# A change to a kernel

A Trainium2 kernel in raw Bass. Each change is traced through the code before it is run; then its result is given, and at the end why.

## The inputs

The reference program's inputs, by name, type and shape:

~~~text
L0_attn_x: float32 [4, 512, 128]
L0_attn_Wq: float32 [128, 128]
L0_attn_bq: float32 [128]
L0_attn_Wk: float32 [128, 128]
L0_attn_bk: float32 [128]
L0_attn_Wv: float32 [128, 128]
L0_attn_bv: float32 [128]
L0_ffn_W_enc: float32 [128, 256]
L0_ffn_b_enc: float32 [256]
L0_ffn_W_s2c: float32 [256, 64]
L0_ffn_b_s2c: float32 [64]
L0_ffn_Wr: float32 [64, 8]
L0_ffn_br: float32 [8]
L0_ffn_W1: float32 [8, 64, 128]
L0_ffn_b1: float32 [8, 128]
L0_ffn_W2: float32 [8, 128, 64]
L0_ffn_b2: float32 [8, 64]
L0_ffn_W_c2s: float32 [64, 256]
L0_ffn_b_c2s: float32 [256]
L0_ffn_W_dec: float32 [256, 128]
L0_ffn_b_dec: float32 [128]
L0_ffn_ln_g: float32 [128]
L0_ffn_ln_b: float32 [128]
~~~

## The kernel

This version passes the check below. Parts that the changes do not touch are left out, as marked.

~~~python
from contextlib import ExitStack
import concourse.bass as bass
from concourse import mybir
ALU = mybir.AluOpType
ACT = mybir.ActivationFunctionType
AX_X = mybir.AxisListType.X
F32 = mybir.dt.float32
BF16 = mybir.dt.bfloat16
U32 = mybir.dt.uint32
P = 128
EPS = 1e-5
WARM_UP = 6
# ... lines 13 to 18 left out
):
    B, S, D = x.shape
    H = W_enc.shape[1]
    M = W_s2c.shape[1]
    E = Wr.shape[1]
    EH = W1.shape[2]
    T = S // P
    TH = T // 2
    SH = S // 2
    HC = H // P
    assert D == P and EH == P and M == 64 and E == 8 and T * D == 512 and HC == 2
    SCALE = float(D) ** -0.5
    R_ENC, R_C2S, R_B1 = 0, HC, 2 * HC
    R_S2C = R_B1 + E
# ... lines 33 to 38 stand in the diff
            return ctx.enter_context(nc.sbuf_tensor(name, shape, dt))
        def psum(name, shape):
            return ctx.enter_context(nc.psum_tensor(name, shape, F32))
        def sem(name):
            return ctx.enter_context(nc.semaphore(name))
# ... lines 44 to 95 left out
        z_squares = sb("z_squares", [P, TH, D])
        z_square_sum = sb("z_square_sum", [P, TH])
        g_all = sb("g_all", [P, D])
# ... lines 99 to 114 stand in the diff
        spikes = sb("spikes", [P, 2, HC, S])
        cont = sb("cont", [P, 2, SH])
# ... lines 117 to 137 left out
        zn = sb("zn", [P, 2, T, D])
        LN_X, LN_ATT, LN_MID, LN_DEC, LN_Z = range(5)
        HALVES = [(0, TH), (TH, T)]
# ... lines 141 to 148 left out
        def parts_done(n, b, i):
            return sum(len(parts(n, k)) for k in range(b)) + i + 1
        stats = sb("stats", [P, 5, 2, T, 6])
        mean_var = sb("mean_var", [P, 5, 2, T, 2])
        eps_term = sb("eps_term", [P, 2, T])
        var_eps = sb("var_eps", [P, 5, 2, T])
# ... lines 155 to 157 left out
        warm = sb("warm", [P, 1])
        zeros = sb("zeros", [P, 4 * P], BF16)
# ... lines 160 to 167 stand in the diff
            return [(ps_a, 0, S)] if b else [(ps_o[:, 0], 0, SH), (ps_o[:, 1], SH, S)]
        def cont_bank(b):
# ... lines 170 to 175 stand in the diff
            return ps_c if b == 0 else ps_o
        HIDDEN_BANKS = [(ps_s, ps_c, ps_s, ps_c), (ps_s, ps_c, ps_o, ps_s), (ps_o, ps_s, ps_c, ps_o)]
# ... lines 178 to 182 left out
        def spikes2_bank(b, h, c):
            return (ps_s if b == B - 1 and c else ps_c)[:, h, c * SH:(c + 1) * SH]
        def token_halves(ap):
            return ap.rearrange("p (h s) -> p h s", h=2)
        def decoded_bank(b, t):
# ... lines 188 to 194 stand in the diff
        def c2s_done(b, c):
            return b + 1 + (c if b == B - 1 else 0)
        def scaled_bank(h):
            return ps_o[:, 1] if h else ps_a
# ... lines 199 to 206 left out
        d_w1 = sem("d_w1")
        d_w2 = sem("d_w2")
# ... lines 209 to 214 stand in the diff
        d_out = sem("d_out")
        g_zero = sem("g_zero")
# ... lines 217 to 222 stand in the diff
        g_rstd = [sem(f"g_rstd{n}") for n in range(5)]
        g_mean = sem("g_mean")
        g_out = sem("g_out")
# ... lines 226 to 239 left out
        pe_o = sem("pe_o")
# ... lines 241 to 252 left out
        a_wa = sem("a_wa")
        a_y = sem("a_y")
# ... lines 255 to 260 stand in the diff
        a_cont = sem("a_cont")
        a_e2 = sem("a_e2")
        a_moe = sem("a_moe")
        a_c2s = sem("a_c2s")
        a_dec_square = sem("a_dec_square")
# ... lines 266 to 276 left out
        v_stats = [sem(f"v_stats{n}") for n in range(5)]
        v_mv = [sem(f"v_mv{n}") for n in range(5)]
# ... lines 279 to 284 stand in the diff
        v_logit = sem("v_logit")
        v_top = sem("v_top")
# ... lines 287 to 290 left out
        v_gated = sem("v_gated")
        v_z1 = sem("v_z1")
# ... lines 293 to 299 left out
        def _(sp):
# ... lines 301 to 321 left out
            for half in range(2):
                sp.dma_start(w1[half * M:(half + 1) * M], W1.rearrange("e m h -> m e h")).then_inc(d_w1, 16)
            sp.dma_start(x_in[:, 2], x_dram[2]).then_inc(d_x[2][0], 16)
            for half in range(2):
                sp.dma_start(w_c2s[half * M:(half + 1) * M], W_c2s).then_inc(d_c2s, 16)
            sp.dma_start(g_all[:, :], ln_g.partition_broadcast(P)).then_inc(d_ln, 16)
            sp.dma_start(b_all[:, :], ln_b.partition_broadcast(P)).then_inc(d_ln, 16)
            sp.dma_start(x_in[:, 3], x_dram[3]).then_inc(d_x[3][0], 16)
            def store(b, i):
                t0, t1 = parts(LN_Z, b)[i]
                if b == 1:
# ... lines 333 to 340 stand in the diff
                    sp.wait_ge(pe_moe, b - 1)
                else:
                    sp.wait_ge(g_zero_rows, 4)
                sp.dma_start(gateT[0:E, b % 2], gates_dram[b].ap()).then_inc(d_gateT[b % 2], 16)
                for j, (e0, e1) in enumerate(FETCHES):
                    sp.dma_start(gate_all[:, b % 2, e0:e1],
# ... lines 347 to 352 left out
            sp.wait_ge(d_out, 16 * parts_done(LN_Z, B - 1, 1))
        @block.gpsimd
        def _(pool):
# ... lines 356 to 361 left out
                                    pattern=[[-1, P]], channel_multiplier=1).then_inc(g_const, 1)
            nc.gpsimd.affine_select(out=centre[:, :], in_=centre[:, :], compare_op=ALU.not_equal, fill=1.0 - 1.0 / P,
# ... lines 364 to 369 stand in the diff
                pool.wait_ge(v_veps[n], parts_done(n, b, i))
                nc.gpsimd.tensor_tensor(rstd[part], var_eps[part], minus_half[:, t0:t1], ALU.pow).then_inc(g_rstd[n], 1)
            def minus_means(b):
                pool.wait_ge(g_rstd[LN_Z], b + 1)
                pool.wait_ge(v_mean, 1)
                nc.gpsimd.tensor_tensor(mean_rstd[:, b % 2], minus_mean[:, b % 2], rstd[:, LN_Z, b % 2],
# ... lines 376 to 382 stand in the diff
            nc.gpsimd.memset(ones_bf[:, :], 1.0).then_inc(g_ones, 1)
            for h in range(2):
                inverse_std(LN_X, 1, h)
            pool.wait_ge(d_s2c, 16)
            nc.gpsimd.tensor_scalar(w_s2c[:, :, :], w_s2c_raw[:, :, :], 0.5, None, ALU.mult).then_inc(g_s2c, 1)
# ... lines 388 to 399 left out
            for m in (1, 2):
                for h in range(2):
                    inverse_std(LN_ATT, m, h)
                    inverse_std(LN_MID, m, h)
            pool.wait_ge(v_wdec, 8)
            pool.wait_ge(v_bdec, 1)
            pool.wait_ge(d_ln, 32)
# ... lines 407 to 412 stand in the diff
            nc.gpsimd.tensor_tensor(b_z_rest[:, :], b_z[:, :], b_z_hi[:, :], ALU.subtract).then_inc(g_bz, 1)
# ... lines 414 to 419 left out
            nc.gpsimd.tensor_copy(b_z_stack[32:33], b_z_mid[32:33]).then_inc(g_bz, 1)
# ... lines 421 to 431 stand in the diff
            inverse_std(LN_Z, 1, 0)
            minus_means(1)
            z_add(1)
            inverse_std(LN_DEC, 2, 0)
            inverse_std(LN_Z, 2, 0)
            inverse_std(LN_DEC, B - 1, 0)
# ... lines 438 to 441 left out
        def _(act):
            def w_out():
                act.wait_ge(pe_wqk, 1)
                act.wait_ge(d_qk_bias, 32)
                for i in range(2):
                    nc.scalar.activation(w_qkT[:, i], ps_c[:, 0, i * D:(i + 1) * D], ACT.Identity,
                                         bias=b_qk[:, i:i + 1], scale=float(P)).then_inc(a_wqk, 1)
            def w_a_out():
                act.wait_ge(pe_wa, 1)
                nc.scalar.activation(w_a[:, :], ps_c[:, 1, 0:D], ACT.Identity, scale=SCALE / P ** 2).then_inc(a_wa, 1)
            def xnT_out(b, halves=(0, 1)):
                for i, (bank, s0, s1) in enumerate(xnT_halves(b)):
                    if i not in halves:
                        continue
                    act.wait_ge(pe_xnT, b + i + (b > 0) + 1)
                    if b == 0:
                        act.wait_ge(g_ones, 1)
                    nc.scalar.activation(xnT[:, b % 2, s0:s1], bank[:, s0:s1], ACT.Identity,
                                         bias=ones[:, 0:1]).then_inc(a_xnT, 1)
# ... lines 461 to 483 stand in the diff
                nc.scalar.activation(hT[:, b % 2], ps_a[:, :], ACT.Identity).then_inc(a_hT, 1)
            def spike(b, c):
                act.wait_ge(pe_enc, HC * b + c + 1)
                nc.scalar.activation(spikes[:, b % 2, c], enc_bank(b, c), ACT.Tanh,
                                     bias=bias_half[:, c:c + 1], scale=0.5).then_inc(a_enc, 1)
            def cont_out(b):
                act.wait_ge(pe_cont, b + 1)
                if b == 0:
                    act.wait_ge(v_bcont, 1)
                nc.scalar.activation(cont[:, b % 2], cont_bank(b)[:, 0:SH], ACT.Identity, bias=b_cont[:, :]).then_inc(a_cont, 1)
            def second_exp(b):
                act.wait_ge(v_diff, b + 1)
                nc.scalar.activation(e2[:, b % 2], top_diff[:, b % 2], ACT.Exp).then_inc(a_e2, 1)
            def gate_out(b):
                act.wait_ge(v_gate_blocks, b + 1)
                act.dma_start(gates_dram[b].ap().rearrange("e (t j r) -> j (e t) r", t=T, r=32),
                              gate_blocks[:, b % 2]).then_inc(d_gate_out[b], 16)
            def moe_out(b):
                act.wait_ge(pe_moe, b + 1)
                nc.scalar.activation(moeT[:, b % 2], ps_t[:, 0:SH], ACT.Identity).then_inc(a_moe, 1)
            def spike2(b, c):
                act.wait_ge(pe_c2s, c2s_done(b, c))
                nc.scalar.activation(spikes2[:, b % 2, c].rearrange("p (h s) -> p h s", h=2),
                                     ps_c[:, :, c * SH:(c + 1) * SH], ACT.Tanh,
                                     bias=bias_half[:, HC + c:HC + c + 1], scale=0.5).then_inc(a_c2s, 1)
# ... lines 509 to 513 left out
            def dec_square(b, i):
                if b >= 2:
                    act.wait_ge(pe_dec, parts_done(LN_DEC, b, i))
                else:
                    act.wait_ge(v_z1, parts_done(LN_DEC, b, i))
                for t in range(*parts(LN_DEC, b)[i]):
                    nc.scalar.activation(dec_squares[:, b % 2, t], decoded(b, t), ACT.Square,
                                         accum_out=dec_square_sum[:, b % 2, t:t + 1]).then_inc(a_dec_square, 1)
# ... lines 522 to 569 left out
            spike(0, 1)
            xnT_out(2)
            attn_squares(1, 1)
            y_out(2)
            cont_out(0)
            exps(2, 0)
# ... lines 576 to 617 stand in the diff
            for c in range(HC):
                spike2(1, c)
            spike(3, 0)
            spike(3, 1)
            gate_out(2)
            cont_out(3)
# ... lines 624 to 640 left out
        def _(pe):
# ... lines 642 to 673 left out
            def project_y(b):
                if b == 0:
                    pe.wait_ge(a_wa, 1)
                for i, (bank, s0, s1) in enumerate(y_halves(b)):
                    pe.wait_ge(a_xnT, b + i + (b > 0) + 1)
                    nc.tensor.matmul(bank[:, s0:s1], w_a[:, :], xnT[:, b % 2, s0:s1],
                                     start=True, stop=True).then_inc(pe_y, 1)
            def project_v(b):
                if b == 0:
                    pe.wait_ge(v_wv, 3)
                    pe.wait_ge(a_y, 2)
                else:
                    pe.wait_ge(a_y, b + 2)
                for t in range(T):
                    mm = nc.tensor.matmul((ps_a if b else ps_o[:, 1])[:, t * P:(t + 1) * P],
                                          xnT[:, b % 2, t * P:(t + 1) * P], wv[:, :], start=True, stop=True)
                mm.then_inc(pe_v, 1)
            def scores(b, t):
# ... lines 692 to 699 left out
                if b == B - 1 and t < 2:
                    pe.wait_ge(v_gated, 6)
                elif T * b + t >= 2:
                    pe.wait_ge(a_exp, T * b + t - 1)
                nc.tensor.matmul(ps_s[:, t % 2], yT[:, b % 2, t * P:(t + 1) * P], xnT[:, b % 2],
                                 start=True, stop=True).then_inc(pe_s, 1)
            def turn_probs(b, t):
                pe.wait_ge(a_exp, T * b + t + 1)
                if T * b + t >= 1:
# ... lines 709 to 716 stand in the diff
                mm.then_inc(pe_pT, 1)
            def attend(b, t):
                pe.wait_ge(a_pT, T * b + t + 1)
                if t == 0:
# ... lines 721 to 733 stand in the diff
                    pe.wait_ge(a_v, b + 2)
# ... lines 735 to 742 stand in the diff
            def encode(b, c):
                pe.wait_ge(a_hT, b + 1)
                if c == 0:
                    if b == 0:
# ... lines 747 to 754 stand in the diff
                                 start=True, stop=True).then_inc(pe_enc, 1)
            def to_cont(b):
                if b == 0:
                    pe.wait_ge(a_pT, 2 * T)
                elif b == 1:
                    pe.wait_ge(a_v, B)
                else:
                    pe.wait_ge(a_hT, B)
                for c in range(HC):
                    pe.wait_ge(a_enc, HC * b + c + 1)
                    for h in range(2):
                        mm = nc.tensor.matmul(cont_bank(b)[h * M:(h + 1) * M, 0:SH], w_s2c[:, c],
# ... lines 767 to 769 left out
            def route(b):
                pe.wait_ge(a_cont, b + 1)
                if b == 0:
                    pe.wait_ge(d_router, 48)
                for u in range(TH):
                    for h in range(2):
                        half = slice(h * M, (h + 1) * M)
                        mm = nc.tensor.matmul(logit_banks(b)[:, h, u * E:(u + 1) * E],
                                              cont[half, b % 2, u * P:(u + 1) * P], w_r[half, :], start=True, stop=True)
                mm.then_inc(pe_logit, 1)
            def hidden_pair(b, p):
# ... lines 781 to 787 stand in the diff
                    if p >= 2:
                        pe.wait_ge(v_gated, E * b + 2 * (p - 1))
                elif b == 2:
                    if p == 0:
                        pe.wait_ge(v_gated, E + 6)
                    elif p == 1:
                        pe.wait_ge(a_c2s, HC * b)
                        pe.wait_ge(v_z1, parts_done(LN_DEC, 1, 1))
                        pe.wait_ge(a_dec_square, T * b)
                    elif p == 2:
                        pe.wait_ge(v_logit, B)
                    else:
                        pe.wait_ge(v_gated, E * b + 2)
                elif p == 2:
                    pe.wait_ge(a_c2s, HC * b)
                else:
                    pe.wait_ge(v_gated, {0: E * 2 + 6, 1: E * 3, 3: E * 3 + 2}[p])
                for e in range(2 * p, 2 * p + 2):
                    for h in range(2):
                        half = slice(h * M, (h + 1) * M)
                        mm = nc.tensor.matmul(hidden_banks(b, e)[:, h], w1[half, e], cont[half, b % 2],
                                              start=True, stop=True)
                mm.then_inc(pe_h, 1)
            def expert_biases(b):
                pe.wait_ge(d_gateT[b % 2], 16 * (b // 2 + 1))
# ... lines 813 to 820 stand in the diff
                else:
                    pe.wait_ge(a_moe, b)
                for h in range(2):
                    nc.tensor.matmul(ps_t[h * M:(h + 1) * M, 0:SH], b2_plus[:, :], gateT[:, b % 2, h * SH:(h + 1) * SH],
                                     start=True, stop=False)
            def expert_out(b, e):
                pe.wait_ge(v_gated, E * b + e + 1)
                for h in range(2):
                    mm = nc.tensor.matmul(ps_t[h * M:(h + 1) * M, 0:SH], w2[:, e], gated[:, e, h * SH:(h + 1) * SH],
                                          start=False, stop=(e == E - 1))
                if e == E - 1:
                    mm.then_inc(pe_moe, 1)
            def to_spikes(b):
                pe.wait_ge(a_moe, b + 1)
                if b == 0:
                    pe.wait_ge(d_c2s, 32)
                for c in range(HC):
                    for h in range(2):
                        half = slice(h * M, (h + 1) * M)
                        mm = nc.tensor.matmul(spikes2_bank(b, h, c), w_c2s[half, c * P:(c + 1) * P],
                                              moeT[half, b % 2], start=True, stop=True)
                    if b == B - 1 or c == HC - 1:
                        mm.then_inc(pe_c2s, 1)
# ... lines 844 to 847 left out
            def decode_part(b, i):
                t0, t1 = parts(LN_DEC, b)[i]
                decode_bias(b, t0, t1)
                for c in range(HC):
                    pe.wait_ge(a_c2s, HC * b + HC * i + c + 1)
                    for t in range(t0, t1):
                        mm = nc.tensor.matmul(decoded(b, t), spikes2[:, b % 2, c, t * P:(t + 1) * P], w_dec[:, c],
                                              start=False, stop=(c == HC - 1 and t == t1 - 1))
                mm.then_inc(pe_dec, 1)
            def decode_scaled(h):
                b = B - 1
                t0, t1 = HALVES[h]
                if h == 0:
                    pe.wait_ge(g_bz, 7)
                    pe.wait_ge(v_z1, parts_done(LN_DEC, b - 1, 0))
                bank = scaled_bank(h)
                nc.tensor.matmul(bank[:, t0 * P:t1 * P].rearrange("p (t d) -> p t d", d=D), ones_bf[:, :],
                                 b_z_stack[:, :].unsqueeze(1).to_broadcast([P, t1 - t0, D]), start=True, stop=False)
                for t in range(t0, t1):
                    for c in range(HC):
                        mm = nc.tensor.matmul(bank[:, t * P:(t + 1) * P], spikes2[:, b % 2, c, t * P:(t + 1) * P],
                                              w_z[:, c], start=False, stop=(c == HC - 1 and t == t1 - 1))
                mm.then_inc(pe_scaled, 1)
            def decode(b, t):
                if b == 0 and t == 0:
# ... lines 873 to 880 stand in the diff
                        decode_bias(b, t0, t1)
                for c in range(HC):
                    mm = nc.tensor.matmul(decoded(b, t), spikes2[:, b % 2, c, t * P:(t + 1) * P], w_dec[:, c],
                                          start=False, stop=(last and c == HC - 1))
                if last:
                    mm.then_inc(pe_dec, 1)
# ... lines 887 to 931 left out
            for e in range(E):
                mm = nc.tensor.matmul(ps_c[0:E, 1, 0:M], b1_diag[:, e], w2[:, e], start=(e == 0), stop=(e == E - 1))
# ... lines 934 to 944 left out
            route(0)
            scores(2, 1)
            project_v(2)
            pe.wait_ge(v_wdec, 8)
            pe.wait_ge(v_logit, 1)
# ... lines 950 to 1004 stand in the diff
            expert_out(1, 6)
            expert_out(1, 7)
            route(2)
            hidden_pair(2, 0)
            to_spikes(1)
# ... lines 1010 to 1044 left out
        def _(dve):
# ... lines 1046 to 1056 left out
            def normed(n, b, i, source, result, done):
                t0, t1 = parts(n, b)[i]
                dve.wait_ge(g_rstd[n], parts_done(n, b, i))
                for t in range(t0, t1):
                    nc.vector.tensor_scalar(result(t), source(t), mean_var[:, n, b % 2, t, 0:1], inv(n, b, t),
                                            ALU.subtract, ALU.mult).then_inc(done, 1)
            def inv(n, b, t):
                return rstd[:, n, b % 2, t:t + 1]
# ... lines 1065 to 1067 left out
            def x_norm(b):
                for i in range(len(parts(LN_X, b))):
                    normed(LN_X, b, i, lambda t: x_in[:, b, t], lambda t: xn[:, b % 2, t], v_xn)
            def row_max(b, t):
                dve.wait_ge(pe_s, T * b + t + 1)
# ... lines 1073 to 1096 stand in the diff
                if b == 0:
                    dve.wait_ge(d_router, 48)
                nc.vector.tensor_tensor(logits[:, i].rearrange("p (r u) e -> p r u e", r=2),
                                        logit_banks(b)[:, :, 0:2 * E].rearrange("p r (u e) -> p r u e", u=2),
                                        br_all[:, :].unsqueeze(1).unsqueeze(1).to_broadcast([P, 2, 2, E]),
                                        ALU.add).then_inc(v_logit, 1)
                dve.wait_ge(v_logit, b + 1)
# ... lines 1104 to 1112 left out
            def router_weights(b):
# ... lines 1114 to 1143 left out
            def router_gates(b):
                router_weights(b)
                router_blocks(b)
            def gate_hidden(b, e):
                pair = (0, 2, 1, 3)[e // 2] if b == 2 else e // 2
                dve.wait_ge(pe_h, E // 2 * b + pair + 1)
                dve.wait_ge(d_gate_in[b % 2][FETCH_OF[e]], 16 * (b // 2 + 1))
                if e == 0 and b >= 1:
                    dve.wait_ge(pe_moe, b)
                nc.vector.scalar_tensor_tensor(token_halves(gated[:, e]), hidden_banks(b, e), b1_minus[:, e:e + 1],
                                               token_halves(gate_all[:, b % 2, e]),
                                               ALU.max, ALU.mult).then_inc(v_gated, 1)
            def dec_scale(b, i):
                t0, t1 = parts(LN_DEC, b)[i]
                if b >= 2:
                    dve.wait_ge(a_dec_square, T * b + t1)
                else:
                    dve.wait_ge(pe_dec, parts_done(LN_DEC, b, i))
                if b == 0:
                    dve.wait_ge(d_ln, 32)
                nc.vector.tensor_tensor(z1[:, b % 2, t0:t1],
                                        decoded_bank(b, t0)[:, t0 * P:t1 * P].rearrange("p (t d) -> p t d", d=D),
                                        g_all[:, :].unsqueeze(1).to_broadcast([P, t1 - t0, D]),
                                        ALU.mult).then_inc(v_z1, 1)
# ... lines 1168 to 1203 left out
            def z_last_var():
                dve.wait_ge(a_z_square, TH)
                nc.vector.tensor_scalar(var_eps[:, LN_Z, (B - 1) % 2, 0:TH], z_square_sum[:, :], 1.0 / D, EPS,
                                        ALU.mult, ALU.add).then_inc(v_veps[LN_Z], 1)
            def z_means(b, i):
                t0, t1 = parts(LN_Z, b)[i]
                nc.vector.tensor_scalar(minus_mean[:, b % 2, t0:t1], mean_var[:, LN_Z, b % 2, t0:t1, 0], -1.0, None,
                                        ALU.mult).then_inc(v_mean, 1)
            def z_centre(b):
                for t in range(T):
                    nc.vector.tensor_scalar(zn[:, b % 2, t], z[:, b % 2, t], mean_var[:, LN_Z, b % 2, t, 0:1], None,
                                            ALU.subtract).then_inc(v_zn, 1)
            def z_add(b, i):
                dve.wait_ge(g_rstd[LN_Z], parts_done(LN_Z, b, i))
# ... lines 1218 to 1224 stand in the diff
            x_stats(0, 1)
            x_norm(0)
# ... lines 1227 to 1231 left out
            nc.vector.tensor_scalar(wv[:, :], ps_s[:, 1, 0:D], wv_mean[:, 0:1], None, ALU.subtract).then_inc(v_wv, 1)
# ... lines 1233 to 1304 left out
            mid_stats(2, 1)
            gate_hidden(0, 4)
            gate_hidden(0, 5)
            mid_norm(2, 1)
            gate_hidden(0, 6)
# ... lines 1310 to 1315 stand in the diff
            nc.vector.tensor_tensor(b_dec_rest[:, :], b_dec_sum[:, :], b_dec_hi[:, :], ALU.subtract).then_inc(v_bdec, 1)
            dve.wait_ge(v_bdec, 3)
            nc.vector.tensor_copy(b_dec_mid[:, :], b_dec_rest[:, :]).then_inc(v_bdec, 1)
            dve.wait_ge(v_bdec, 4)
            nc.vector.tensor_copy(b_dec_stack[0:1], b_dec_hi[0:1]).then_inc(v_bdec, 1)
# ... lines 1321 to 1341 stand in the diff
            mid_norm(3, 1)
            gate_hidden(1, 6)
            gate_hidden(1, 7)
# ... lines 1345 to 1405 left out
~~~

## The check

Each version is built for the chip and then run in the instruction-level simulator with its race detector on. The run must end, and the outputs must be finite and agree with the reference within bounds. A version can fail by a data race, a semaphore race, a deadlock, NaN or inf, wrong values, a read of memory that it has not written, or a refusal by the build. The simulator fills memory that was never written with NaN and refuses most reads of bytes that still belong to an earlier tile.

## Change 1, to the kernel above

~~~diff
--- before.py
+++ after.py
@@ -33,6 +33,7 @@
     ROWS = R_S2C + 1
     x_dram = x.rearrange("b (p t) d -> b p t d", t=T)
     out_dram = out.rearrange("b (p t) d -> b p t d", t=T)
+    v_dram = nc.dram_tensor("v_last", [P, T * (D + 1)], F32)
     gates_dram = [nc.dram_tensor(f"gates{b}", [E, S], F32) for b in range(B)]
     with ExitStack() as ctx:
         def sb(name, shape, dt=F32):
@@ -99,16 +100,19 @@
         b_all = sb("b_all", [P, D])
         x_in = sb("x_in", [P, B, T, D])
         x_mid = sb("x_mid", [P, B, T, D])
-        x_out = sb("x_out", [P, B, T, D])
         xn = sb("xn", [P, 2, T, D])
         xnT = sb("xnT", [P, 2, S])
         yT = sb("yT", [P, 2, S])
-        v = sb("v", [P, 2, T, D])
+        v = sb("v", [P, 2, T, D + 1])
         neg_max = sb("neg_max", [P, 2, T])
         prob_sum = sb("prob_sum", [P, 2, T])
         probs = sb("probs", [P, 2, T, S])
         probsT = sb("probsT", [P, 2, T, T, P])
+        blocks = probsT[:, (B - 1) % 2].rearrange("p t a (b r) -> p (t a) b r", r=32)
+        v_all = sb("v_all", [P, T, T, D + 1])
+        att = sb("att", [P, T, D + 1])
         squares = sb("squares", [P, 2, T, D])
+        mid_square_sum = sb("mid_square_sum", [P, T])
         square_sum = sb("square_sum", [P, 2, T])
         hn = sb("hn", [P, 2, T, D])
         hT = sb("hT", [P, 2, S])
@@ -160,8 +164,8 @@
         ps_s = psum("ps_s", [P, 2, S])
         ps_t = psum("ps_t", [P, S])
         ps_a = psum("ps_a", [P, S])
-        ps_o = psum("ps_o", [P, 2, S])
-        ps_c = psum("ps_c", [P, 2, S])
+        ps_oc = psum("ps_oc", [P, 4, S])
+        ps_o, ps_c = ps_oc[:, 0:2], ps_oc[:, 2:4]
         def xnT_halves(b):
             return [(ps_a, 0, S)] if b else [(ps_a, 0, SH), (ps_t, SH, S)]
         def y_halves(b):
@@ -170,6 +174,8 @@
             return ps_a if b else ps_t
         def attn_out(t):
             return ps_o[:, t // TH, t % TH * P:(t % TH + 1) * P]
+        def attended(b, t):
+            return att[:, t, 0:D] if b == B - 1 else attn_out(t)
         def enc_bank(b, c):
             return (ps_c if b == 0 else ps_o)[:, c]
         def logit_banks(b):
@@ -188,7 +194,7 @@
             if b == B - 1:
                 return ps_o[:, 0] if t >= TH else ps_t
             if b != 1:
-                return ps_a
+                return ps_a if b else ps_t
             return ps_t if t < TH else ps_c[:, 0]
         def decoded(b, t):
             return decoded_bank(b, t)[:, t * P:(t + 1) * P]
@@ -209,6 +215,8 @@
         d_c2s = sem("d_c2s")
         d_dec = sem("d_dec")
         d_ln = sem("d_ln")
+        d_v_out = sem("d_v_out")
+        d_v_all = sem("d_v_all")
         d_gateT = [sem(f"d_gateT{i}") for i in range(2)]
         d_gate_out = [sem(f"d_gate_out{b}") for b in range(B)]
         d_gate_in = [[sem(f"d_gate_in{i}{j}") for j in range(len(FETCHES))] for i in range(2)]
@@ -217,6 +225,7 @@
         g_const = sem("g_const")
         g_centre = sem("g_centre")
         g_ones = sem("g_ones")
+        g_v_ones = sem("g_v_ones")
         g_s2c = sem("g_s2c")
         g_zero_rows = sem("g_zero_rows")
         g_warm = sem("g_warm")
@@ -255,6 +264,8 @@
         a_v = sem("a_v")
         a_exp = sem("a_exp")
         a_pT = sem("a_pT")
+        a_att = sem("a_att")
+        a_mid_square = sem("a_mid_square")
         a_square = sem("a_square")
         a_hT = sem("a_hT")
         a_enc = sem("a_enc")
@@ -279,6 +290,7 @@
         v_veps = [sem(f"v_veps{n}") for n in range(5)]
         v_xn = sem("v_xn")
         v_max = sem("v_max")
+        v_blocks = sem("v_blocks")
         v_epst = sem("v_epst")
         v_mid = sem("v_mid")
         v_hn = sem("v_hn")
@@ -333,8 +345,16 @@
                     sp.wait_ge(g_out, 1)
                 else:
                     sp.wait_ge(v_out, T * (b // 2) + t1 + (T if b == B - 1 else 0))
-                sp.dma_start(out_dram[b, :, t0:t1], x_out[:, b, t0:t1]).then_inc(d_out, 16)
+                sp.dma_start(out_dram[b, :, t0:t1], x_in[:, b, t0:t1]).then_inc(d_out, 16)
             for b in range(B):
+                if b == 1:
+                    sp.wait_ge(g_v_ones, 1)
+                    sp.wait_ge(a_v, B)
+                    sp.dma_start(v_dram.ap(), v[:, (B - 1) % 2].rearrange("p t d -> p (t d)")).then_inc(d_v_out, 16)
+                    sp.wait_ge(d_v_out, 16)
+                    for i in range(T):
+                        sp.dma_start(v_all[32 * i:32 * (i + 1)].rearrange("a j t d -> a j (t d)"),
+                                     v_dram.ap().rearrange("(j a) x -> a j x", j=T)).then_inc(d_v_all, 16)
                 sp.wait_ge(d_gate_out[b], 16)
                 if b >= 2:
                     sp.wait_ge(v_gated, E * (b - 1))
@@ -364,6 +384,7 @@
                                     base=0, pattern=[[-1, P]], channel_multiplier=1).then_inc(g_centre, 1)
             nc.gpsimd.memset(inv_row[:, :], 1.0 / P).then_inc(g_centre, 1)
             nc.gpsimd.memset(ones[:, :], 1.0).then_inc(g_ones, 1)
+            nc.gpsimd.memset(v[:, (B - 1) % 2, :, D:D + 1], 1.0).then_inc(g_v_ones, 1)
             def inverse_std(n, b, i):
                 t0, t1 = parts(n, b)[i]
                 part = (slice(None), n, b % 2, slice(t0, t1))
@@ -376,7 +397,7 @@
                                         ALU.mult).then_inc(g_mean, 1)
             def z_add(b):
                 pool.wait_ge(a_zn, T)
-                nc.gpsimd.tensor_tensor(x_out[:, b], zn[:, b % 2], x_mid[:, b], ALU.add).then_inc(g_out, 1)
+                nc.gpsimd.tensor_tensor(x_in[:, b], zn[:, b % 2], x_mid[:, b], ALU.add).then_inc(g_out, 1)
             pool.wait_ge(g_const, 1)
             for h in range(2):
                 inverse_std(LN_X, 0, h)
@@ -407,6 +428,11 @@
             nc.gpsimd.tensor_tensor(w_scaled[:, :, :], w_dec[:, :, :],
                                     g_all[:, :].unsqueeze(1).to_broadcast([P, HC, D]), ALU.mult).then_inc(g_scaled, 1)
             nc.gpsimd.tensor_tensor(b_scaled[:, :], b_dec_sum[:, :], g_all[:, :], ALU.mult).then_inc(g_scaled, 1)
+            inverse_std(LN_ATT, 3, 0)
+            inverse_std(LN_ATT, 3, 1)
+            inverse_std(LN_MID, 3, 0)
+            inverse_std(LN_DEC, 0, 0)
+            inverse_std(LN_MID, 3, 1)
             pool.wait_ge(v_scaled, 2 * (HC + 2) + HC + 2)
             nc.gpsimd.tensor_copy(b_z_hi[:, :], b_z[:, :]).then_inc(g_bz, 1)
             pool.wait_ge(g_bz, 1)
@@ -421,11 +447,6 @@
             pool.wait_ge(g_bz, 6)
             nc.gpsimd.tensor_tensor(b_z_stack[64:65], b_z_rest[64:65], b_z_mid[64:65], ALU.subtract).then_inc(g_bz, 1)
             pool.wait_ge(g_bz, 7)
-            inverse_std(LN_ATT, 3, 0)
-            inverse_std(LN_MID, 3, 0)
-            inverse_std(LN_ATT, 3, 1)
-            inverse_std(LN_DEC, 0, 0)
-            inverse_std(LN_MID, 3, 1)
             inverse_std(LN_Z, 0, 0)
             inverse_std(LN_DEC, 1, 0)
             inverse_std(LN_DEC, 1, 1)
@@ -461,23 +482,41 @@
             def y_out(b):
                 for i, (bank, s0, s1) in enumerate(y_halves(b)):
                     act.wait_ge(pe_y, b + i + (b > 0) + 1)
-                    nc.scalar.activation(yT[:, b % 2, s0:s1], bank[:, s0:s1], ACT.Identity).then_inc(a_y, 1)
+                    if b < B - 1:
+                        nc.scalar.activation(yT[:, b % 2, s0:s1], bank[:, s0:s1], ACT.Identity).then_inc(a_y, 1)
+                    else:
+                        nc.scalar.activation(yT[:, b % 2].rearrange("d (t i r) -> d i t r", t=T, i=T),
+                                             bank[:, :].rearrange("d (i t r) -> d i t r", i=T, t=T),
+                                             ACT.Identity).then_inc(a_y, 1)
             def values_out(b):
                 act.wait_ge(pe_v, b + 1)
-                nc.scalar.activation(v[:, b % 2], (ps_a[:, :] if b else ps_o[:, 1]).rearrange("p (t d) -> p t d", t=T),
+                nc.scalar.activation(v[:, b % 2, :, 0:D], (ps_a[:, :] if b else ps_o[:, 1]).rearrange("p (t d) -> p t d", t=T),
                                      ACT.Identity).then_inc(a_v, 1)
             def exps(b, t):
                 act.wait_ge(v_max, T * b + t + 1)
                 nc.scalar.activation(probs[:, b % 2, t], ps_s[:, t % 2], ACT.Exp, bias=neg_max[:, b % 2, t:t + 1],
-                                     accum_out=prob_sum[:, b % 2, t:t + 1]).then_inc(a_exp, 1)
+                                     accum_out=prob_sum[:, b % 2, t:t + 1] if b < B - 1 else None).then_inc(a_exp, 1)
             def pT_out(b, t):
                 act.wait_ge(pe_pT, T * b + t + 1)
                 nc.scalar.activation(probsT[:, b % 2, t], ps_t[:, :].rearrange("p (k q) -> p k q", k=T),
                                      ACT.Identity).then_inc(a_pT, 1)
+            def att_out():
+                act.wait_ge(pe_o, 2 * B - 1)
+                nc.scalar.activation(att[:, :, :], ps_oc[:, :, 0:D + 1], ACT.Identity).then_inc(a_att, 1)
+            def mid_square(h):
+                b = B - 1
+                act.wait_ge(v_mid, T * b + TH * (h + 1))
+                for t in range(TH * h, TH * (h + 1)):
+                    nc.scalar.activation(squares[:, b % 2, t], x_mid[:, b, t], ACT.Square, scale=-1.0,
+                                         bias=mean_var[:, LN_X, b % 2, t, 0:1],
+                                         accum_out=mid_square_sum[:, t:t + 1]).then_inc(a_mid_square, 1)
             def attn_squares(b, h):
-                act.wait_ge(pe_o, 2 * b + h + 1)
+                if b < B - 1:
+                    act.wait_ge(pe_o, 2 * b + h + 1)
+                else:
+                    act.wait_ge(a_att, 1)
                 for t in range(TH * h, TH * (h + 1)):
-                    nc.scalar.activation(squares[:, b % 2, t], attn_out(t), ACT.Square,
+                    nc.scalar.activation(squares[:, b % 2, t], attended(b, t), ACT.Square,
                                          accum_out=square_sum[:, b % 2, t:t + 1]).then_inc(a_square, 1)
             def hT_out(b):
                 act.wait_ge(pe_hT, b + 1)
@@ -576,42 +615,41 @@
             second_exp(0)
             exps(2, 1)
             values_out(2)
-            for b in range(2):
-                n, m = b + 1, b + 2
-                more = m + 1 < B
-                if not more:
-                    for c in range(HC):
-                        spike2(b - 1, c)
-                pT_out(m, 0)
-                if not more:
-                    second_exp(b)
-                exps(m, 2)
-                pT_out(m, 1)
-                hT_out(n)
-                gate_out(b)
-                exps(m, 3)
-                pT_out(m, 2)
-                attn_squares(m, 0)
-                if more:
-                    xnT_out(m + 1)
-                pT_out(m, 3)
-                if more:
-                    y_out(m + 1)
-                attn_squares(m, 1)
-                if more:
-                    values_out(m + 1)
-                else:
-                    dec_square(b - 1, 0)
-                spike(n, 0)
-                spike(n, 1)
-                if more:
-                    exps(m + 1, 0)
-                    exps(m + 1, 1)
-                else:
-                    hT_out(3)
-                if more:
-                    moe_out(b)
-                    cont_out(n)
+            pT_out(2, 0)
+            exps(2, 2)
+            pT_out(2, 1)
+            hT_out(1)
+            gate_out(0)
+            exps(2, 3)
+            pT_out(2, 2)
+            attn_squares(2, 0)
+            xnT_out(3)
+            pT_out(2, 3)
+            y_out(3)
+            attn_squares(2, 1)
+            values_out(3)
+            spike(1, 0)
+            spike(1, 1)
+            exps(3, 0)
+            exps(3, 1)
+            cont_out(1)
+            moe_out(0)
+            second_exp(1)
+            spike2(0, 0)
+            exps(3, 2)
+            spike2(0, 1)
+            exps(3, 3)
+            gate_out(1)
+            hT_out(2)
+            dec_square(0, 0)
+            att_out()
+            attn_squares(3, 0)
+            attn_squares(3, 1)
+            mid_square(0)
+            mid_square(1)
+            spike(2, 0)
+            spike(2, 1)
+            hT_out(3)
             cont_out(2)
             moe_out(1)
             second_exp(2)
@@ -709,8 +747,6 @@
                     pe.wait_ge(a_pT, T * b + t)
                 if t == 0 and b == 2:
                     pe.wait_ge(a_cont, 1)
-                if t == 0 and b == B - 1:
-                    pe.wait_ge(a_moe, 1)
                 for k in range(T):
                     mm = nc.tensor.transpose(ps_t[:, k * P:(k + 1) * P], probs[:, b % 2, t, k * P:(k + 1) * P],
                                              ident[:, :])
@@ -721,13 +757,24 @@
                     pe.wait_ge(a_v, b + 1)
                 if b >= 1 and t % TH == 0:
                     pe.wait_ge(v_mid, T * (b - 1) + t + TH)
-                if b == B - 1 and t == 0:
-                    pe.wait_ge(v_logit, B - 2)
                 for k in range(T):
-                    mm = nc.tensor.matmul(attn_out(t), probsT[:, b % 2, t, k], v[:, b % 2, k],
+                    mm = nc.tensor.matmul(attn_out(t), probsT[:, b % 2, t, k], v[:, b % 2, k, 0:D],
                                           start=(k == 0), stop=(k == T - 1))
                 if t % TH == TH - 1:
                     mm.then_inc(pe_o, 1)
+            def attend_last():
+                pe.wait_ge(v_blocks, T)
+                pe.wait_ge(d_v_all, 16 * T)
+                pe.wait_ge(v_mid, T * (B - 1))
+                pe.wait_ge(v_logit, 2)
+                pe.wait_ge(a_c2s, HC)
+                pe.wait_ge(v_gated, E)
+                for j in range(S // 32):
+                    for i in range(T):
+                        rows = slice(32 * i, 32 * (i + 1))
+                        mm = nc.tensor.matmul(ps_oc[:, i, 0:D + 1], blocks[rows, j].rearrange("p t r -> p (t r)"),
+                                              v_all[rows, j % T, j // T], start=(j == 0), stop=(j == S // 32 - 1))
+                mm.then_inc(pe_o, 1)
             def turn_h(b):
                 pe.wait_ge(v_hn, T * (b + 1))
                 if b < 2:
@@ -735,8 +782,7 @@
                 elif b == 2:
                     pe.wait_ge(a_cont, b)
                 else:
-                    pe.wait_ge(v_z1, 1)
-                    pe.wait_ge(a_dec_square, T)
+                    pe.wait_ge(a_hT, 3)
                 for t in range(T):
                     mm = nc.tensor.transpose(ps_a[:, t * P:(t + 1) * P], hn[:, b % 2, t], ident[:, :])
                 mm.then_inc(pe_hT, 1)
@@ -747,8 +793,10 @@
                         pe.wait_ge(d_enc, 16)
                         pe.wait_ge(v_bias, 1)
                         pe.wait_ge(v_b2, 1)
-                    elif b < B - 1:
+                    elif b == 1:
                         pe.wait_ge(v_mid, T * (b + 2))
+                    elif b == 2:
+                        pe.wait_ge(a_att, 1)
                     else:
                         pe.wait_ge(v_logit, B - 1)
                 nc.tensor.matmul(enc_bank(b, c), w_enc[:, c * P:(c + 1) * P], hT[:, b % 2],
@@ -781,7 +829,11 @@
                 if b == 0 and p == 0:
                     pe.wait_ge(d_w1, 32)
                 if b < 2:
+                    if b == 1:
+                        pe.wait_ge(a_exp, T * B)
                     if p == 1:
+                        if b == 1:
+                            pe.wait_ge(a_att, 1)
                         pe.wait_ge(v_bdec, 1)
                         pe.wait_ge(v_logit, b + 1)
                         pe.wait_ge(a_c2s, HC * b)
@@ -813,8 +865,11 @@
                 if b == 0:
                     pe.wait_ge(v_b2, 1)
                     pe.wait_ge(d_w2, 32)
-                if b + 2 < B:
-                    pe.wait_ge(a_pT, T * (b + 3))
+                if b == 0:
+                    pe.wait_ge(a_pT, T * 3)
+                elif b == 1:
+                    pe.wait_ge(v_z1, 1)
+                    pe.wait_ge(a_dec_square, T)
                 elif b == 2:
                     pe.wait_ge(v_z1, parts_done(LN_DEC, 1, 0))
                     pe.wait_ge(a_dec_square, T + TH)
@@ -873,8 +928,6 @@
                     pe.wait_ge(v_bdec, 7)
                 if t == 0:
                     pe.wait_ge(a_c2s, HC * (b + 1))
-                if b == 0 and t == 0:
-                    pe.wait_ge(a_hT, 3)
                 last = any(t == t1 - 1 for _, t1 in parts(LN_DEC, b))
                 for t0, t1 in parts(LN_DEC, b):
                     if t == t0:
@@ -950,55 +1003,54 @@
             for c in range(HC):
                 mm = nc.tensor.matmul(ps_c[:, 0, 0:D], ones[:, :], w_dec[:, c], start=(c == 0), stop=(c == HC - 1))
             mm.then_inc(pe_bdec, 1)
-            for b in range(2):
-                n, m = b + 1, b + 2
-                more = m + 1 < B
-                if not more:
-                    turn_h(n)
-                turn_probs(m, 0)
-                scores(m, 2)
-                attend(m, 0)
-                turn_probs(m, 1)
-                if more:
-                    turn_h(n)
-                scores(m, 3)
-                attend(m, 1)
-                turn_probs(m, 2)
-                if more:
-                    turn_x(m + 1)
-                else:
-                    decode(b - 1, 0)
-                    decode(b - 1, 1)
-                attend(m, 2)
-                turn_probs(m, 3)
-                if more:
-                    project_y(m + 1)
-                else:
-                    decode(b - 1, 2)
-                    decode(b - 1, 3)
-                attend(m, 3)
-                if more:
-                    project_v(m + 1)
-                hidden_pair(b, 0)
-                hidden_pair(b, 1)
-                expert_biases(b)
-                for e in range(4):
-                    expert_out(b, e)
-                hidden_pair(b, 2)
-                hidden_pair(b, 3)
-                encode(n, 0)
-                encode(n, 1)
-                if more:
-                    scores(m + 1, 0)
-                    scores(m + 1, 1)
-                else:
-                    turn_h(3)
-                if more:
-                    for e in range(4, E):
-                        expert_out(b, e)
-                    to_cont(n)
-                    to_spikes(b)
-                    route(n)
+            turn_probs(2, 0)
+            scores(2, 2)
+            attend(2, 0)
+            turn_probs(2, 1)
+            turn_h(1)
+            scores(2, 3)
+            attend(2, 1)
+            turn_probs(2, 2)
+            turn_x(3)
+            attend(2, 2)
+            turn_probs(2, 3)
+            project_y(3)
+            attend(2, 3)
+            project_v(3)
+            hidden_pair(0, 0)
+            hidden_pair(0, 1)
+            expert_biases(0)
+            for e in range(4):
+                expert_out(0, e)
+            hidden_pair(0, 2)
+            hidden_pair(0, 3)
+            encode(1, 0)
+            encode(1, 1)
+            scores(3, 0)
+            scores(3, 1)
+            to_cont(1)
+            expert_out(0, 4)
+            expert_out(0, 5)
+            route(1)
+            expert_out(0, 6)
+            expert_out(0, 7)
+            scores(3, 2)
+            to_spikes(0)
+            scores(3, 3)
+            turn_h(2)
+            for t in range(T):
+                decode(0, t)
+            attend_last()
+            hidden_pair(1, 0)
+            hidden_pair(1, 1)
+            expert_biases(1)
+            for e in range(4):
+                expert_out(1, e)
+            hidden_pair(1, 2)
+            hidden_pair(1, 3)
+            encode(2, 0)
+            encode(2, 1)
+            turn_h(3)
             expert_out(1, 4)
             expert_out(1, 5)
             to_cont(2)
@@ -1073,24 +1125,44 @@
                 nc.vector.tensor_reduce(neg_max[:, b % 2, t:t + 1], ps_s[:, t % 2], AX_X, ALU.max,
                                         negate=True).then_inc(v_max, 1)
             def attn_var(b, h):
-                dve.wait_ge(a_exp, T * b + TH * (h + 1))
                 part = slice(TH * h, TH * (h + 1))
-                nc.vector.scalar_tensor_tensor(eps_term[:, b % 2, part], prob_sum[:, b % 2, part], EPS,
-                                               prob_sum[:, b % 2, part], ALU.mult, ALU.mult).then_inc(v_epst, 1)
+                if b < B - 1:
+                    dve.wait_ge(a_exp, T * b + TH * (h + 1))
+                    sums = prob_sum[:, b % 2, part]
+                else:
+                    dve.wait_ge(a_att, 1)
+                    sums = att[:, part, D]
+                nc.vector.scalar_tensor_tensor(eps_term[:, b % 2, part], sums, EPS, sums,
+                                               ALU.mult, ALU.mult).then_inc(v_epst, 1)
                 dve.wait_ge(v_epst, 2 * b + h + 1)
                 dve.wait_ge(a_square, T * b + TH * (h + 1))
                 nc.vector.scalar_tensor_tensor(var_eps[:, LN_ATT, b % 2, part], square_sum[:, b % 2, part], 1.0 / D,
                                                eps_term[:, b % 2, part], ALU.mult,
                                                ALU.add).then_inc(v_veps[LN_ATT], 1)
-            def mid_stats(b, h):
+            def turn_blocks(t):
+                dve.wait_ge(a_exp, T * (B - 1) + t + 1)
+                dve.wait_ge(pe_o, 4)
+                nc.vector.transpose(blocks[:, :, t], probs[:, (B - 1) % 2, t]).then_inc(v_blocks, 1)
+            def mid_add(b, h):
                 dve.wait_ge(g_rstd[LN_ATT], parts_done(LN_ATT, b, h))
                 for t in range(TH * h, TH * (h + 1)):
-                    nc.vector.scalar_tensor_tensor(x_mid[:, b, t], attn_out(t), inv(LN_ATT, b, t), x_in[:, b, t],
+                    nc.vector.scalar_tensor_tensor(x_mid[:, b, t], attended(b, t), inv(LN_ATT, b, t), x_in[:, b, t],
                                                    ALU.mult, ALU.add).then_inc(v_mid, 1)
+            def mid_var(h):
+                part = slice(TH * h, TH * (h + 1))
+                dve.wait_ge(a_mid_square, TH * (h + 1))
+                nc.vector.tensor_scalar(var_eps[:, LN_MID, (B - 1) % 2, part], mid_square_sum[:, part], 1.0 / D, EPS,
+                                        ALU.mult, ALU.add).then_inc(v_veps[LN_MID], 1)
+            def mid_stats(b, h):
+                mid_add(b, h)
                 dve.wait_ge(v_mid, T * b + TH * (h + 1))
                 statistics(LN_MID, b, h, lambda t: x_mid[:, b, t])
             def mid_norm(b, h):
-                normed(LN_MID, b, h, lambda t: x_mid[:, b, t], lambda t: hn[:, b % 2, t], v_hn)
+                dve.wait_ge(g_rstd[LN_MID], parts_done(LN_MID, b, h))
+                for t in range(TH * h, TH * (h + 1)):
+                    nc.vector.tensor_scalar(hn[:, b % 2, t], x_mid[:, b, t],
+                                            mean_var[:, LN_MID if b < B - 1 else LN_X, b % 2, t, 0:1], inv(LN_MID, b, t),
+                                            ALU.subtract, ALU.mult).then_inc(v_hn, 1)
             def router_top(b):
                 i = b % 2
                 dve.wait_ge(pe_logit, b + 1)
@@ -1218,7 +1290,7 @@
                 for t in range(*parts(LN_Z, b)[i]):
                     if b < B - 1:
                         dve.wait_ge(v_zn, T * (b // 2) + t + 1)
-                    nc.vector.scalar_tensor_tensor(x_out[:, b, t], (zn if b < B - 1 else z)[:, b % 2, t], inv(LN_Z, b, t),
+                    nc.vector.scalar_tensor_tensor(x_in[:, b, t], (zn if b < B - 1 else z)[:, b % 2, t], inv(LN_Z, b, t),
                                                    x_mid[:, b, t], ALU.mult, ALU.add).then_inc(v_out, 1)
             nc.vector.memset(zeros[:, :], 0.0).then_inc(v_zeros, 1)
             x_stats(0, 0)
@@ -1310,6 +1382,8 @@
             gate_hidden(0, 7)
             row_max(3, 0)
             row_max(3, 1)
+            turn_blocks(0)
+            turn_blocks(1)
             dve.wait_ge(v_bdec, 1)
             nc.vector.tensor_copy(b_dec_hi[:, :], b_dec_sum[:, :]).then_inc(v_bdec, 1)
             dve.wait_ge(v_bdec, 2)
@@ -1321,21 +1395,27 @@
             nc.vector.tensor_copy(b_dec_stack[32:33], b_dec_mid[32:33]).then_inc(v_bdec, 1)
             nc.vector.tensor_tensor(b_dec_stack[64:65], b_dec_rest[64:65], b_dec_mid[64:65], ALU.subtract).then_inc(
                 v_bdec, 1)
-            scaled_weights()
             router_top(1)
             router_index(1)
+            router_weights(1)
             row_max(3, 2)
-            router_gates(1)
+            router_blocks(1)
             row_max(3, 3)
+            turn_blocks(2)
+            turn_blocks(3)
+            dec_scale(0, 0)
+            scaled_weights()
             attn_var(3, 0)
-            mid_stats(3, 0)
-            dec_scale(0, 0)
+            mid_add(3, 0)
+            attn_var(3, 1)
             gate_hidden(1, 0)
-            attn_var(3, 1)
-            for e in range(1, 4):
-                gate_hidden(1, e)
+            gate_hidden(1, 1)
+            mid_add(3, 1)
+            gate_hidden(1, 2)
+            mid_var(0)
+            gate_hidden(1, 3)
             dec_var(0, 0)
-            mid_stats(3, 1)
+            mid_var(1)
             mid_norm(3, 0)
             gate_hidden(1, 4)
             gate_hidden(1, 5)
~~~

### Trace

1. Hunks in order.
- `v_dram` [128, 516] is added.
- SBUF: `x_out` goes. `v` grows to D+1 columns. `blocks` (a view of `probsT[:, 1]`), `v_all`, `att` and `mid_square_sum` come in.
- PSUM: `ps_o` and `ps_c` become halves of the four-bank `ps_oc`. `attended` is new, and `decoded_bank(0)` moves from `ps_a` to `ps_t`.
- Semaphores: `d_v_out`, `d_v_all`, `g_v_ones`, `a_att`, `a_mid_square`, `v_blocks`.
- SP: stores read `x_in`, and V goes through DRAM at `b == 1`.
- Pool: a memset of the ones column. `z_add` writes `x_in`. Five `inverse_std` calls move ahead of the `b_z` chain.
- ACT: a permuted `y_out(3)`, `att_out` and `mid_square`, with the loop unrolled.
- PE: `attend_last` replaces `turn_probs(3)` and `attend(3)`. Waits change in `turn_h`, `encode`, `hidden_pair`, `expert_biases` and `decode`.
- DVE: `turn_blocks`, `mid_add`, `mid_var`, a new `mid_norm`, and a new order.

2. Index algebra of the last attention. `y_out(3)` puts bank column 128i+32t+r at yT column 128t+32i+r. Score tile t, partition 32i+r, is therefore query token 128i+32t+r. The Trainium skill's VectorE page says the transpose works on independent 32×32 blocks, so `blocks[32i+a, j, t, r]` = probs[32i+r, t, 32j+a]. The stationary column t*32+r is token 128i+32t+r, which is partition 32t+r of tile i, written to bank i. The moving operand `v_all[rows, j % T, j // T]` holds V of partition 32(j%4)+a, tile j//4. That is key 32j+a. For j=0, 5 and 15 the keys start at 0, 160 and 480, as they must.

3. Does `v_all` hold those bytes? Source `"(j a) x -> a j x"` reads DRAM row 32j+a, and the destination is 32 partitions for each i. Column D is written by `memset(v[:, (B - 1) % 2, :, D:D + 1], 1.0)`. The others come from `values_out(3)`, which writes only `0:D`. SP waits for `g_v_ones` 1 and `a_v` 4, then for `d_v_out` 16. PE waits for `d_v_all` 64, the full total of four DMAs. No partial count is used.

4. Row tiles and banks. Each i uses rows 32i to 32i+31 and bank i. The skill's PSUM page warns about two row tiles writing one bank; here the four banks are distinct. Each bank has one group, `start=(j == 0)`, over 129 columns, within 512. Only the last matmul increments, and the skill states that matmuls complete in program order. `pe_o` goes from 6 to 7, and `att_out` waits for 2*4-1 = 7.

5. Banks free before `attend_last`? `ps_o` held attend(2) (`v_mid` 12), encode(1) (`a_enc` 4, waited on in `to_cont(1)`) and logits(1) (`v_logit` 2). `ps_c` held hidden(0) (`v_gated` 8) and spikes2(0) (`a_c2s` 2). All these waits are present. `turn_blocks` overwrites `probsT[:, 1]`, last read by attend(1), and waits for `pe_o` 4.

6. Does encode(2), writing `ps_o`, hit hidden(1,2)? Read directly, `HIDDEN_BANKS[1][2]` is `ps_o`. The selecting function is left out. The waits fit tuple 0 for b=0 and b=1: p=2 waits for E*b+2 and reuses `ps_s`, while p=3 waits for E*b+4 and reuses `ps_c`. For b=2, p=0 waits for E+6, which releases `ps_s` after pair 2 of batch 1. So batch 1 uses s, c, s, c. This correction removes the clash, and `a_att` 1 frees `ps_o` for encode(2). Pair (1,1) in `ps_c` also waits for `a_att`; pair (1,0) in `ps_s` waits for `a_exp` 16.

7. `ps_t` and `ps_a`. decode(0) writes `ps_t` after `to_spikes(0)` waited for `a_moe` 1. `expert_biases(1)` then waits for `v_z1` 1 and `a_dec_square` 4, covering both readers. turn_h(2) in `ps_a` follows `a_cont` 2, turn_h(3) waits for `a_hT` 3, and to_cont(2) for `a_hT` 4. The removed `a_hT` wait in `decode` guarded `ps_a`, which decode(0) no longer writes.

8. Deadlock by queue.
- PE runs scores(3,1), to_cont(1), route(1), expert_out(0,7), scores(3,2) with `a_exp` 13, to_spikes(0), then scores(3,3) with `a_exp` 14.
- ACT runs exps(3,0), exps(3,1), cont_out(1), moe_out(0), second_exp(1), spike2(0,0), exps(3,2), spike2(0,1), exps(3,3).
- DVE runs row_max(3,0) and (3,1), turn_blocks 0 and 1, router_top(1), router_weights(1), row_max(3,2), router_blocks, row_max(3,3).

second_exp(1) needs only route(1). row_max(3,2) needs `pe_s` 15, which needs `a_exp` 13. exps(3,3) needs scores(3,3), behind moe_out(0) only. These drain.

9. Next phase. dec_scale(0,0) needs decode(0), which stands before `attend_last`. dec_square needs `v_z1` 1. `attend_last` needs turn_blocks(3), which precedes dec_scale. `att_out`, the squares, attn_var(3,0), Pool, mid_add, then mid_square(0) with `v_mid` 14 and mid_square(1) with 16. mid_add(3,1) stands before mid_var(0), so ACT is not starved. gate_hidden(1,0) needs pair (1,0), directly after `attend_last`.

10. Pool order. Its waits run ATT(3,0), ATT(3,1), MID(3,0), DEC(0,0), MID(3,1). DVE produces attn_var 0 and 1, mid_var(0), dec_var(0,0), mid_var(1), the same order. scaled_weights precedes these on DVE, and the Pool inputs incremented on `g_scaled` precede them too. Its body is left out, so further waits cannot be read. SP's lines 347-352 are also unseen; nothing printed blocks its arrival at b=1.

11. Mean substitution. `mid_norm(3)` and `mid_square` use the LN_X mean of parity 1. That slot's final batch is 3. V comes from `wv` with its row mean subtracted, so attention rows have zero mean and x_mid keeps the mean of x_in. Square(-x+mean) summed over D, times 1/D, plus EPS is the variance. The unnormalised attention uses `att[:, part, D]`, the row sum in unpermuted order, squared times EPS, as before. `squares[:, 1]` is rewritten only after `a_square` has passed through Pool to `v_mid`.

12. `x_in` as output. DVE's mid_add is the last reader of each batch, and Pool's write of batch 1 waits for `a_zn`, downstream of `v_mid` through the decoder. The stores wait for `v_out` or `g_out`.

13. Legality. `nc.vector.transpose` has input [128, 512] and output [128, 16, 32], equal in elements but not in rank; whether the builder compares shapes is not shown. The permuted activation has three free dims. PSUM stays at 2+1+1+4 = 8 banks. SBUF changes by -8192 +32 +8256 +2064 +16 = 2176 bytes, a small growth.

14. No step reached a fault. The riskiest access is `attend_last` writing all four `ps_oc` banks, closed by `pe.wait_ge(v_gated, E)` with `v_mid`, `v_logit` and `a_c2s`. The transpose's operand shapes and the unseen bodies leave some doubt. The forecast is a pass.

Verdict before the run: it passes the check (chance of passing: 79 in 100).

### Result

The version passed the check. It also gave the right result on a Trainium2 chip.

## Why change 1 passed

A near version deadlocked:

~~~text
DeadlockException: Deadlock detected!
simulate(): machine quiescent with 30 timeline(s) still parked — deadlock:
  core 0 I-105: parked on SemWait { wait: SyncWait { sync_type: semaphore, id: 123, ant_name: Some("d_gate_out2"), wait_mode: sem_ge_imm, wait_value: Some(16), wait_reg: None }, receive_overhead_ns: 0 }
  core 0 I-1630: parked on SemWait { wait: SyncWait { sync_type: semaphore, id: 183, ant_name: Some("a_att"), wait_mode: sem_ge_imm, wait_value: Some(1), wait_reg: None }, receive_overhead_ns: 7 }
[cut]
~~~

From that version to this one:

~~~diff
--- before.py
+++ after.py
@@ -1404,7 +1404,7 @@
             turn_blocks(2)
             turn_blocks(3)
+            dec_scale(0, 0)
             scaled_weights()
             attn_var(3, 0)
-            dec_scale(0, 0)
             mid_add(3, 0)
             attn_var(3, 1)
~~~

The easiest place to break is the cross-wait between the ACT and DVE queues around the last attention. ACT runs `dec_square(0, 0)` before `att_out()`, and for b=0 the former waits for `v_z1` 1. Only `dec_scale(0, 0)` on DVE gives that count. On DVE, `attn_var(3, 0)` opens with `dve.wait_ge(a_att, 1)`, and `a_att` comes from `att_out()`. Both engines run their queues in order, so `dec_scale(0, 0)` must stand ahead of `attn_var(3, 0)`; the passing version has it before `scaled_weights()`. Its input exists by then: PE issues `decode(0, t)` before `attend_last()`, and neither waits for `a_att`.

The near version places `dec_scale(0, 0)` after `attn_var(3, 0)`. DVE then waits for `a_att`, ACT waits in `dec_square` for `v_z1`, and neither can move. The message fits: I-1630 is parked on `a_att` >= 1, likely in `attn_var(3, 0)` on DVE or in `hidden_pair(1, 1)` on PE. I-105, waiting for `d_gate_out2`, is a downstream victim. The ACT entry is not in the printed part. The rule, in-order queues, comes from the Trainium skill's PSUM page; the cycle itself comes from the code.

The trace in hindsight. The forecast was right. Step 9 decided the vital order: it notes that `dec_scale(0, 0)` needs `decode(0)` and that `dec_square` needs `v_z1` 1. It does not say that `att_out()` stands behind `dec_square` on ACT while `attn_var(3, 0)` waits for `a_att`, so the tightest cycle was only half closed. Step 14 names bank reuse as the main risk instead.

Step 8 is false in "behind moe_out(0) only": `exps(3, 3)` waits for `v_max` 16, so `row_max(3, 3)` and the router work before it count too. `scores(3, 3)` itself waits for `a_exp` 14, and `to_spikes(0)` before it also waits for `d_c2s` 32. "second_exp(1) needs only route(1)" is also too narrow: it waits for `v_diff` 2, which DVE's router work gives only after `row_max(3, 0)`, `row_max(3, 1)`, `turn_blocks(0)`, `turn_blocks(1)` and the `v_bdec` chain.

The result settles the transpose shapes in step 13 and the unseen bodies and SP lines in step 10. Step 6 inferred the bank selector from waits.

To carry over. When work is reordered on two in-order queues that wait on each other, list for each wait the instructions ahead of its producer on the producer's queue, and check that none needs something placed after the waiting instruction.
